# A change to a kernel

A Trainium2 kernel in raw Bass. Each change is traced through the code before it is run; then its result is given, and at the end why.

## The inputs

From the reference program:

~~~python
kernel_name = 'mk_xattn_ffn_d1_seqx_r8_371e19'
~~~

The reference program's inputs, by name, type and shape:

~~~text
x: float32 [32, 64, 128]
ctx_1024: float32 [32, 64, 128]
L0_xattn_Wq: float32 [128, 128]
L0_xattn_bq: float32 [128]
L0_xattn_Wk: float32 [128, 128]
L0_xattn_bk: float32 [128]
L0_xattn_Wv: float32 [128, 128]
L0_xattn_bv: float32 [128]
L0_ffn_gate_w: float32 [128, 8]
L0_ffn_gate_b: float32 [8]
L0_ffn_w1: float32 [8, 128, 1024]
L0_ffn_b1: float32 [8, 1024]
L0_ffn_w2: float32 [8, 512, 128]
L0_ffn_b2: float32 [8, 128]
~~~

## The kernel

This version passes the check below. Parts that the changes do not touch are left out, as marked.

~~~python
from contextlib import ExitStack
import numpy as np
import concourse.bass as bass
from concourse import mybir
F32 = mybir.dt.float32
F32R = mybir.dt.float32r
BF16 = mybir.dt.bfloat16
I32 = mybir.dt.int32
ALU = mybir.AluOpType
ACT = mybir.ActivationFunctionType
AX = mybir.AxisListType.X
P = 128
BATCH, SEQ, D = 32, 64, 128
TOK = BATCH * SEQ
NT = TOK // P
G = NT // 2
SLOTS = SEQ // 2
E = 8
FF = 512
FC = FF // P
CH = 2
XT = 256
MAX_TILES = (CH * TOK - E) // XT + E
HALVES = XT // P
AHEAD = 3
NCOL = HALVES * (MAX_TILES + AHEAD)
HOT_STARTS = (0, NT // 2, NT, CH * NT - NT // 2, CH * NT - NT // 4)
HOT_PARTS = tuple(zip(HOT_STARTS, HOT_STARTS[1:] + (CH * NT,)))
QUAD = D // 4
NEG = -3.0e38
LN_EPS = 1e-5
LOGISTIC_R, LOGISTIC_N = 3.9, 10
_W = [("ident", 128), ("fwd", 2 * 128), ("alt", 2 * 2), ("wave", 1), ("dc", 128), ("pick", 3),
# ... lines 34 to 39 left out
NCONST = _at
NFIRST = COL["inv"][0]
FROM_RE = {(0, 0, 0): (0, 1), (0, 0, 1): (2, 1), (1, 0, 0): (2, -1), (1, 0, 1): (0, 1),
           (0, 1, 0): (1, 1), (0, 1, 1): (3, 1), (1, 1, 0): (3, 1), (1, 1, 1): (1, -1)}
FROM_IM = {(0, 0, 0): (1, -1), (0, 0, 1): (3, -1), (1, 0, 0): (3, -1), (1, 0, 1): (1, 1),
           (0, 1, 0): (0, 1), (0, 1, 1): (2, 1), (1, 1, 0): (2, -1), (1, 1, 1): (0, 1)}
def constants():
# ... lines 47 to 51 left out
    def put(name, v):
        c[:, COL[name][0]:COL[name][1]] = np.asarray(v, np.float64).reshape(P, -1)
# ... lines 54 to 66 left out
    weight = np.array([cubed[0]] + [cubed[j] + np.conj(cubed[SEQ - j]) for j in range(1, SLOTS)])
    turn = weight[:, None] * np.exp(2j * np.pi * np.outer(k, s) / SEQ) / SEQ / 2
    inv = np.zeros((P, 2, 3, P))
    for b in range(4):
# ... lines 71 to 79 left out
    put("wave", np.tile(1.0 + 0.1 * wave, 2))
# ... lines 81 to 83 left out
    put("iota", np.tile(np.arange(P), (P, 1)))
    put("pcol", np.arange(P))
    put("choice", np.tile(1 + np.arange(CH * NT), (P, 1)))
    put("rev", np.tile(E - np.arange(E), (P, 1)))
    put("steps", np.tile(XT * np.arange(E), (P, 1)))
    reset = np.ones((P, E, NT))
    reset[:, :, 0] = 0
    put("reset", reset)
    put("dummy", P + CH * TOK + P * np.arange(NCOL)[None, :] + np.arange(P)[:, None])
    put("dc", np.tile(SEQ * (np.arange(P) % SLOTS == 0), (P, 1)))
    put("pick", np.eye(P)[:, :3])
# ... lines 95 to 98 left out
class Steps:
    def __init__(self, eng, sem):
        self.eng, self.sem, self.n, self.base = eng, sem, 0, 0
    def done(self, ins):
        ins.then_inc(self.sem, 1)
        self.n += 1
    def settle(self):
        self.eng.wait_ge(self.sem, self.base + self.n)
    def enter(self, at, per_body):
        self.start, self.per_body = self.n, per_body
        self.base, self.n = self.start + at * per_body, 0
    def leave(self, times):
        assert self.n == self.per_body, (self.n, self.per_body)
        self.base, self.n = 0, self.start + times * self.per_body
def build(nc, x, ctx_in, wq, bq, wk, bk, wv, bv, gate_w, gate_b, w1, b1, w2, b2, cst, nyq, out, mem_scale):
    xn_dram = nc.dram_tensor("xn_rows", [TOK, D], F32, kind="Internal").ap()
    y_rows = CH * TOK + P * NCOL
    y_dram = nc.dram_tensor("y_rows", [y_rows, D], F32, kind="Internal").ap()
    tiles = lambda ap: ap.rearrange("(t p) d -> p t d", p=P)
    x_t, ctx_t, out_t, xn_t = tiles(x), tiles(ctx_in), tiles(out), tiles(xn_dram)
    with ExitStack() as ctx:
        def sb(name, shape, dt=F32):
            return ctx.enter_context(nc.sbuf_tensor(name, shape, dt))
        def sem(name):
            return ctx.enter_context(nc.semaphore(name))
# ... lines 124 to 153 left out
        q_basis = sb("q_basis", [P, 2, 256])
        prod1 = sb("prod1", [P, 4, 256])
        half1 = sb("half1", [P, 4, 128])
        prod2 = sb("prod2", [P, 4, 256])
        half2 = sb("half2", [P, 4, 128])
        mat = sb("mat", [P, 2, 2, 64])
        mat2 = sb("mat2", [P, 2, 2, 64])
        sums = sb("sums", [P, 2, 14 * QUAD])
        q_n = sb("q_n", [BATCH, 128])
        prod_n = sb("prod_n", [BATCH, 2, 256])
# ... lines 164 to 167 left out
        logit2 = sb("logit2", [P, NT, E])
        rt = sums[:].rearrange("p a b -> p (a b)")[:, 0:6 * NT * E].rearrange("p (n t e) -> p n t e", n=6, e=E)
        hot = sb("hot", [P, CH, NT, E])
        chosen = sb("chosen", [P, E, NT])
# ... lines 172 to 186 left out
            "p (n c) -> p n c", c=NCOL)
        hot_val = shared_b[:].bitcast(BF16).rearrange("p (n a c) -> p n a c", a=2, c=NCOL)
        row = sb("row", [P, 6, NCOL])
        lists_all = sb("lists_all", [P, MAX_TILES + 2 * AHEAD, 2, HALVES], I32)
        taken, taken_a = sb("taken", [1, 2]), sb("taken_a", [1, 1])
        lists_now = sb("lists_now", [P, 2, 2, HALVES], I32)
        xg, y_sb = spec[:, 0], spec[:, 1]
        xT_hi = sb("xT_hi", [P, XT], F32R)
        xT_lo = sb("xT_lo", [P, XT], F32R)
        act, silu = prod1, prod2
        x_now = sb("x_now", [P, HALVES, D])
        y_in = xq
        xnT = res = ctx_sb
        bank = ctx.enter_context(nc.psum_tensor("bank", [P, 8, 512], F32))
        def C(name, rows=P):
            return const[0:rows, COL[name][0]:COL[name][1]]
        def sums_from(m2, s):
            n0 = m2[:, 0].rearrange("p q (c d) -> p q c d", d=QUAD)
            n1 = m2[:, 1].rearrange("p q (c d) -> p q c d", d=QUAD)
            add = s.rearrange("p (q r d) -> p q r d", q=2, d=QUAD)[:, :, 0:5:4]
            sub = s[:, 3 * QUAD:9 * QUAD].rearrange("p (q r d) -> p q r d", q=2, d=QUAD)[:, :, 0:3:2]
            return (add, n0[:, :, ::-1], n1), (sub, n0[:, ::-1, ::-1], n1[:, ::-1])
        const_in, rest_in, ctx_in_s, w_in, small_in = (sem(n) for n in ("const_in", "rest_in", "ctx_in", "w_in", "small_in"))
        x_in = [sem(f"x_in{c}") for c in range(2)]
        bias_in, b1_in, w1_hi_ready, w1_ready = (sem(n) for n in ("bias_in", "b1_in", "w1_hi_ready", "w1_ready"))
        w1_in = [sem(f"w1_in{i}") for i in range(3)]
        w2_in, nyq_in, padded = sem("w2_in"), sem("nyq_in"), sem("padded")
        w_turned, basis_ready, parts_ready, bias_ready, b1_turned, b1_ready = (
            sem(n) for n in ("w_turned", "basis_ready", "parts_ready", "bias_ready", "b1_turned", "b1_ready"))
        v_step, p_step, a_step = sem("v_step"), sem("p_step"), sem("a_step")
        var_ready, sd_ready, norm_ready, exp_ready, scale_ready = (
            sem(n) for n in ("var_ready", "sd_ready", "norm_ready", "exp_ready", "scale_ready"))
        q_ready, nyq_dft, nyq_spec, nyq_proj, nyq_q, nyq_sums = (
            sem(n) for n in ("q_ready", "nyq_dft", "nyq_spec", "nyq_proj", "nyq_q", "nyq_sums"))
        q_basis_ready = sem("q_basis_ready")
        dft_done, spec_ready, proj_done, prod1_ready, half1_ready, prod2_ready, half2_ready, sums_ready, att_done, x1_ready = (
            sem(n) for n in ("dft_done", "spec_ready", "proj_done", "prod1_ready", "half1_ready", "prod2_ready",
                             "half2_ready", "sums_ready", "att_done", "x1_ready"))
        var2_ready, sd2_ready, scale2_ready, xn_ready, xn_out, xn_turned, xnT_first, xnT_ready, gate_done = (
            sem(n) for n in ("var2_ready", "sd2_ready", "scale2_ready", "xn_ready", "xn_out", "xn_turned",
                             "xnT_first", "xnT_ready", "gate_done"))
        gap_ready, gap_exp, rowsum_ready, counted, bounds_ready, hot_hi_ready, hot_p_ready, hot_c_ready, hots_ready, listed, rows_ready = (
            sem(n) for n in ("gap_ready", "gap_exp", "rowsum_ready", "counted", "bounds_ready", "hot_hi_ready", "hot_p_ready", "hot_c_ready", "hots_ready",
                             "listed", "rows_ready"))
        gathered = [[sem(f"gathered{par}{h}") for h in range(HALVES)] for par in range(2)]
        scattered = [[sem(f"scattered{par}{h}") for h in range(HALVES)] for par in range(2)]
        x_moved, xT_turned, xT_hi_ready, xT_ready, up_done, silu_ready, act_ready, down_done, y_ready = (
            sem(n) for n in ("x_moved", "xT_turned", "xT_hi_ready", "xT_ready", "up_done", "silu_ready", "act_ready", "down_done", "y_ready"))
        lists_taken = sem("lists_taken")
        y_in_s = [sem(f"y_in{c}") for c in range(4)]
        p_ready, second_ready, res_ready, out_done = (sem(n) for n in ("p_ready", "second_ready", "res_ready", "out_done"))
        block = ctx.enter_context(nc.Block())
        @block.sync
        def _(sp):
            for c in range(2):
                sp.dma_start(x_sb[:, 8 * c:8 * c + 8, :], x_t[:, 8 * c:8 * c + 8, :]).then_inc(x_in[c], 16)
            sp.dma_start(ctx_sb[:], ctx_t).then_inc(ctx_in_s, 16)
            sp.dma_start(const[:, NFIRST:], cst[:, NFIRST:]).then_inc(rest_in, 16)
            sp.wait_ge(padded, 4)
            sp.dma_start(nyq_inv[0:BATCH, :], nyq).then_inc(nyq_in, 16)
            sp.wait_ge(small_in, 48)
            for i, (first, end) in enumerate(((0, 2), (2, 4), (4, E))):
                sp.dma_start(w1_raw[i], w1[first:end].rearrange("e d h -> d e h")).then_inc(w1_in[i], 16)
            for c in range(4):
                sp.wait_ge(xn_ready, 4 * (c + 1))
                sp.dma_start(xn_t[:, 4 * c:4 * c + 4, :], q_sb[:, 4 * c:4 * c + 4, :]).then_inc(xn_out, 16)
            sp.wait_ge(w1_ready, E)
            sp.dma_start(w2_sb[:], w2.rearrange("e (c f) d -> f (e c) d", f=P)).then_inc(w2_in, 16)
            sp.wait_ge(bounds_ready, 1)
# ... lines 256 to 269 left out
        def _(a):
# ... lines 271 to 288 left out
            def to_basis(m, table):
                for (r, ri, c), (part, sign) in table.items():
                    at = r * 128 + ri * 64 + c * QUAD
                    nc.scalar.activation(basis[:, :, m, at:at + QUAD], turned[:, :, part * QUAD:(part + 1) * QUAD],
                                         ACT.Copy, scale=float(sign)).then_inc(basis_ready, 1)
            to_basis(0, FROM_RE)
            to_basis(1, FROM_IM)
            def high_parts(i):
                a.wait_ge(w1_in[i], 16)
                for j in range(2):
                    nc.scalar.activation(w1_hi[:, 2 * i + j, :], w1_raw[i][:, j, :], ACT.Copy).then_inc(w1_hi_ready, 1)
            high_parts(0)
            a.wait_ge(scale_ready, 1)
            def normalise(tiles):
                for t in tiles:
                    nc.scalar.activation(q_sb[:, t, :], x_sb[:, t, :], ACT.Identity,
                                         bias=tok[:, 10, t:t + 1], scale=tok[:, 9, t:t + 1]).then_inc(q_ready, 1)
            def keep_spectra(g, par):
                a.wait_ge(dft_done, g + 1)
                nc.scalar.activation(spec[:, par].rearrange("p s r n -> p (s r n)"), bank[:, par, :],
                                     ACT.Copy).then_inc(spec_ready, 1)
            def keep_q(g, par):
                a.wait_ge(proj_done, g + 1)
                nc.scalar.activation(q_basis[:, par, :], bank[:, 2 + par, 0:256], ACT.Copy).then_inc(q_basis_ready, 1)
            normalise(range(0, 4))
            keep_spectra(0, 0)
# ... lines 315 to 326 left out
            a.wait_ge(w1_in[2], 16)
            with a.Fori(1, G // 2 - 1) as i:
                for par in range(2):
                    keep_q(2 * i + par, par)
# ... lines 331 to 336 left out
            def keep_xnT(b):
                a.wait_ge(xn_turned, b + 1)
                nc.scalar.activation(xnT[:, 4 * b:4 * b + 4, :].rearrange("p t n -> p (t n)"), bank[:, b, :],
                                     ACT.Copy).then_inc(xnT_first, 1)
# ... lines 341 to 359 left out
            def keep_xT_hi(n):
                a.wait_ge(xT_turned, n + 1)
                nc.scalar.activation(xT_hi[:], bank[:, 4, 0:XT], ACT.Copy).then_inc(xT_hi_ready, 1)
# ... lines 363 to 366 left out
            for e in range(E):
                with a.Fori(ends[e - 1] if e else 0, ends[e]) as t:
                    for c in range(FC):
                        a.wait_ge(up_done, FC * t + c + 1)
# ... lines 371 to 380 left out
        def _(v):
            st = Steps(v, v_step)
            def op(fn, *args, **kw):
                if st.n:
                    st.settle()
                st.done(fn(*args, **kw))
            tt, ts, stt, cp = nc.vector.tensor_tensor, nc.vector.tensor_scalar, nc.vector.scalar_tensor_tensor, nc.vector.tensor_copy
            def ln_moments(part):
                me, mo, ve, vo = (stats[:, part, j] for j in (1, 4, 2, 5))
                st.done(tt(tok[:, 0, part], me, mo, ALU.add))
                st.done(tt(tok[:, 1, part], me, mo, ALU.subtract))
                st.done(tt(tok[:, 2, part], ve, vo, ALU.add))
                st.settle()
                st.done(ts(tok[:, 0, part], tok[:, 0, part], 0.5, None, ALU.mult))
                st.done(tt(tok[:, 1, part], tok[:, 1, part], tok[:, 1, part], ALU.mult))
                op(stt, tok[:, 1, part], tok[:, 1, part], D / 4.0, tok[:, 2, part], ALU.mult, ALU.add)
                st.settle()
                st.done(ts(tok[:, 2, part], tok[:, 1, part], 1.0 / D, LN_EPS, ALU.mult, ALU.add))
                return ts(tok[:, 1, part], tok[:, 1, part], 1.0 / D, None, ALU.mult)
            def ln_rstd(part):
                st.done(nc.vector.reciprocal(tok[:, 4, part], tok[:, 3, part]))
                op(tt, tok[:, 5, part], tok[:, 4, part], tok[:, 4, part], ALU.mult)
                op(tt, tok[:, 5, part], tok[:, 5, part], tok[:, 2, part], ALU.mult)
                op(ts, tok[:, 5, part], tok[:, 5, part], -0.5, 1.5, ALU.mult, ALU.add)
                op(tt, tok[:, 4, part], tok[:, 4, part], tok[:, 5, part], ALU.mult)
# ... lines 406 to 410 left out
            for c in range(2):
                v.wait_ge(x_in[c], 16)
                for t in range(8 * c, 8 * c + 8):
                    st.done(nc.vector.bn_stats(stats[:, t, :], x_sb[:, t, :]))
            st.settle()
            ln_moments(every).then_inc(var_ready, 1)
            v.wait_ge(var_ready, 1)
            v.wait_ge(sd_ready, 2)
            ln_rstd(every)
            st.settle()
            tt(tok[:, 5, :], tok[:, 4, :], tok[:, 6, :], ALU.mult).then_inc(norm_ready, 1)
            v.wait_ge(exp_ready, 1)
            op(ts, tok[:, 8, :], tok[:, 7, :], 1.0, None, ALU.add)
            op(nc.vector.reciprocal, tok[:, 8, :], tok[:, 8, :])
            for _ in range(LOGISTIC_N):
# ... lines 426 to 429 left out
            op(stt, tok[:, 9, :], tok[:, 8, :], C("wave"), tok[:, 4, :], ALU.mult, ALU.mult)
            st.settle()
            stt(tok[:, 10, :], tok[:, 9, :], -1.0, tok[:, 0, :], ALU.mult, ALU.mult).then_inc(scale_ready, 1)
            st.done(cp(dc3[0:3, :], C("dc", 3)))
            v.wait_ge(parts_ready, 1)
            parts = bsplit[:, 2, :].rearrange("p (s d) -> p s d", s=3)
            for (r, ri, c), (part, sign) in FROM_RE.items():
                at = r * 128 + ri * 64 + c * QUAD
                ts(bbasis[0:3, :, at:at + QUAD], parts[:, :, part * QUAD:(part + 1) * QUAD], float(sign), None,
                   ALU.mult).then_inc(bias_ready, 1)
            v.wait_ge(b1_turned, 1)
            cp(b1_col[:], bank[:, 5, 0:E * 2 * FC]).then_inc(b1_ready, 1)
            v.wait_ge(rest_in, 16)
            st.done(cp(tri_b[:], C("tri")))
            st.done(cp(ones_b[:], C("ones")))
            st.done(cp(iota_b[:], C("iota")))
            st.done(cp(choice_b[:], C("choice")))
            def multiply(left, right, prod, rows=P):
                n = prod.shape[1]
                for j in range(2):
                    l = left[:, :, j * QUAD:(j + 1) * QUAD].unsqueeze(2).to_broadcast([rows, n, 4, QUAD])
                    r = right[:, 128 * j:128 * j + 128].rearrange("p (m c) -> p m c", c=QUAD).unsqueeze(
                        1).to_broadcast([rows, n, 4, QUAD])
                    o = prod[:, :, 128 * j:128 * j + 128].rearrange("p n (m c) -> p n m c", c=QUAD)
                    last = tt(o, l, r, ALU.mult)
                return last
            def combine(half, dst):
                h = half[:].rearrange("p (i q) n -> p i q n", i=2)
                st.done(tt(dst[:, :, 0, :], h[:, :, 0, 0:64], h[:, :, 1, 64:128], ALU.subtract))
                st.done(tt(dst[:, :, 1, :], h[:, :, 0, 64:128], h[:, :, 1, 0:64], ALU.add))
            def residual(g, par):
                v.wait_ge(att_done, g + 1)
                pair = bass.ds(2 * g, 2)
                tt(x1_sb[:, pair, :], x_sb[:, pair, :], bank[:, 6 + par, 0:256].rearrange("p (t d) -> p t d", t=2),
                   ALU.add).then_inc(x1_ready, 1)
            def residual_stats(g):
                v.wait_ge(x1_ready, g + 1)
                for j in range(2):
                    st.done(nc.vector.bn_stats(stats[:, bass.ds(2 * g + j, 1), :], x1_sb[:, bass.ds(2 * g + j, 1), :]))
            def finish(g, par):
                v.wait_ge(half2_ready, g + 1)
                combine(half2, mat2)
            def finish_sums(g, par):
                (o, n0, n1), (o2, m0, m1) = sums_from(mat2, sums[:, par])
                tt(o, n0, n1, ALU.add)
                tt(o2, m0, m1, ALU.subtract).then_inc(sums_ready, 1)
            def stage(g, par, residuals, has_before=True, beside=None):
                qk = bank[:, 2 + par, :].rearrange("p (s n) -> p s n", s=2)
                left = q_basis[:, par, :].rearrange("p (n d) -> p n d", n=4)
                v.wait_ge(q_basis_ready, g + 1)
                multiply(left, qk[:, 1, :], prod1).then_inc(prod1_ready, 1)
                if has_before:
                    finish(g - 1, 1 - par)
                for r, p in residuals:
                    residual(r, p)
                if has_before:
                    st.settle()
                    finish_sums(g - 1, 1 - par)
                if beside:
                    beside()
                v.wait_ge(half1_ready, g + 1)
                combine(half1, mat)
                for r, p in residuals:
                    residual_stats(r)
                st.settle()
                multiply(mat[:].rearrange("p i q d -> p (i q) d"), bank[:, 4 + par, 0:256], prod2).then_inc(prod2_ready, 1)
            STAGE_STEPS = 2 + 2 + 2
            stage(0, 0, [], has_before=False)
            stage(1, 1, [])
            def combine_n(dst):
                st.done(tt(half_n[:], prod_n[:, :, 0:128], prod_n[:, :, 128:256], ALU.add))
                st.settle()
                tt(dst[:, 0, :], half_n[:, 0, 0:64], half_n[:, 1, 64:128], ALU.subtract).then_inc(nyq_sums, 1)
                tt(dst[:, 1, :], half_n[:, 0, 64:128], half_n[:, 1, 0:64], ALU.add).then_inc(nyq_sums, 1)
            v.wait_ge(nyq_q, 1)
            st.done(multiply(q_n[:].rearrange("p (n d) -> p n d", n=2), bank[0:BATCH, 6, 256:512], prod_n, BATCH))
            st.settle()
            combine_n(mat_n)
            def nyquist_v():
                v.wait_ge(nyq_sums, 2)
                st.done(multiply(mat_n, bank[0:BATCH, 7, 128:384], prod_n, BATCH))
            stage(2, 0, [], beside=nyquist_v)
            st.settle()
            combine_n(sums_n[0:BATCH])
            v.wait_ge(w1_ready, 2)
            stage(3, 1, [(0, 0), (1, 1)])
            with v.Fori(2, G // 2) as i:
                st.enter(i - 2, 2 * STAGE_STEPS)
                for par in range(2):
                    g = 2 * i + par
                    stage(g, par, [(g - 2, par)])
                st.leave(G // 2 - 2)
            first = slice(0, NT - 4)
            rest = slice(NT - 4, NT)
            st.settle()
            ln_moments(first).then_inc(var2_ready, 1)
            finish(G - 1, 1)
            st.settle()
            finish_sums(G - 1, 1)
            def scale2(part, n):
                v.wait_ge(var2_ready, n)
                v.wait_ge(sd2_ready, n)
                ln_rstd(part)
                st.settle()
                stt(tok[:, 10, part], tok[:, 4, part], -1.0, tok[:, 0, part], ALU.mult, ALU.mult).then_inc(scale2_ready, 1)
            scale2(first, 1)
            residual(G - 2, 0)
            residual_stats(G - 2)
            residual(G - 1, 1)
            residual_stats(G - 1)
            st.settle()
            ln_moments(rest).then_inc(var2_ready, 1)
            scale2(rest, 2)
            def keep_xnT(b):
                v.wait_ge(xn_turned, b + 1)
                cp(xnT[:, 4 * b:4 * b + 4, :].rearrange("p t n -> p (t n)"), bank[:, b, :]).then_inc(xnT_ready, 1)
            keep_xnT(2)
            HALF = NT // 2
            wide = lambda ap: ap.unsqueeze(2).to_broadcast([P, HALF, E])
            rev = C("rev").unsqueeze(1).to_broadcast([P, HALF, E])
            v.wait_ge(small_in, 48)
            def choose(part, src, best, onehot):
                op(nc.vector.tensor_reduce, best, src, AX, ALU.max)
                op(tt, rt[:, 0, part], src, wide(best), ALU.is_equal)
                op(tt, rt[:, 1, part], rt[:, 0, part], rev, ALU.mult)
                op(nc.vector.tensor_reduce, tok[:, 14, part], rt[:, 1, part], AX, ALU.max)
                op(tt, onehot, rev, wide(tok[:, 14, part]), ALU.is_equal)
            for n, part in enumerate((slice(0, HALF), slice(HALF, NT))):
                v.wait_ge(gate_done, part.stop)
                op(tt, logit[:, part], bank[:, 4 + n, part.start * E:part.stop * E].rearrange("p (t e) -> p t e", e=E),
                   gb_sb[:].to_broadcast([P, HALF, E]), ALU.add)
                choose(part, logit[:, part], tok[:, 11, part], hot[:, 0, part])
                op(stt, logit2[:, part], hot[:, 0, part], NEG, logit[:, part], ALU.mult, ALU.add)
                if n == 0:
                    keep_xnT(3)
                choose(part, logit2[:, part], tok[:, 15, part], hot[:, 1, part])
            st.settle()
            by_e = lambda ap: ap.rearrange("p t e -> p e t")
            st.done(tt(chosen[:], by_e(hot[:, 0]), by_e(hot[:, 1]), ALU.add))
            tt(tok[:, 12, :], tok[:, 15, :], tok[:, 11, :], ALU.subtract).then_inc(gap_ready, 1)
            op(nc.vector.tensor_tensor_scan, ranks[:].rearrange("p e t -> p (e t)"), C("reset"),
               chosen[:].rearrange("p e t -> p (e t)"), 0.0, ALU.mult, ALU.add)
            st.settle()
            cp(rowsum[:], ranks[:, :, NT - 1]).then_inc(rowsum_ready, 1)
            v.wait_ge(counted, 1)
# ... lines 575 to 577 left out
            op(nc.vector.tensor_reduce, ex[:, 1, :], ex2[:], AX, ALU.add)
            op(ts, ex[:, 1, :], ex[:, 1, :], 1.0, None, ALU.max)
            op(nc.vector.tensor_tensor_scan, ex[:, 2, :], C("ones")[:, 0:E], ex[:, 1, :], 0.0, ALU.mult, ALU.add)
            op(tt, ex[:, 3, :], ex[:, 2, :], ex[:, 1, :], ALU.subtract)
            cp(bounds[:], ex[:, 2, :]).then_inc(bounds_ready, 1)
            op(stt, ex[:, 4, :], ex[:, 3, :], float(XT), bank[:, 3, 0:E], ALU.mult, ALU.add)
            op(tt, slot_e[:], ranks[:], chosen[:], ALU.subtract)
            op(tt, slot_e[:], slot_e[:], ex[:, 4, :].unsqueeze(2).to_broadcast([P, E, NT]), ALU.add)
            st.settle()
            for j in range(CH):
                st.done(tt(rt[:, 2 + j], hot[:, j], slot_e[:].rearrange("p e t -> p t e"), ALU.mult))
            st.settle()
            for j in range(CH):
                st.done(nc.vector.tensor_reduce(slot[:, j * NT:(j + 1) * NT], rt[:, 2 + j], AX, ALU.add))
            op(cp, slot_i[:, 0, :], slot[:])
            st.settle()
            st.done(ts(slot_i[:, 1, :], slot_i[:, 0, :], 7, None, ALU.logical_shift_right))
            st.done(ts(slot_i[:, 2, :], slot_i[:, 0, :], P - 1, None, ALU.bitwise_and))
            op(cp, slot_f[:], slot_i[:, 1:3, :])
            st.settle()
            for j in range(CH):
                n = slice(j * NT, (j + 1) * NT)
# ... lines 600 to 611 left out
            op(ts, row[:, 3, :], row[:, 0, :], float(P + TOK), float(-TOK), ALU.is_ge, ALU.mult)
            st.done(ts(row[:, 1, :], row[:, 0, :], 0.0, None, ALU.is_equal))
            op(stt, row[:, 4, :], row[:, 0, :], float(-P), row[:, 3, :], ALU.add, ALU.add)
            st.done(tt(row[:, 2, :], row[:, 1, :], C("dummy"), ALU.mult))
            st.settle()
            ts(lists_all[:, 0:MAX_TILES + AHEAD, 0, :], by_tile(row[:, 4, :]), 0.0, None, ALU.max).then_inc(rows_ready, 1)
            op(tt, row[:, 2, :], row[:, 2, :], row[:, 0, :], ALU.add)
            st.settle()
            ts(lists_all[:, AHEAD:, 1, :], by_tile(row[:, 2, :]), float(-P), None, ALU.add).then_inc(rows_ready, 1)
            v.wait_ge(gap_exp, 1)
            op(ts, tok[:, 5, :], tok[:, 13, :], 1.0, None, ALU.add)
            op(nc.vector.reciprocal, tok[:, 6, :], tok[:, 5, :])
            st.settle()
            tt(tok[:, 7, :], tok[:, 13, :], tok[:, 6, :], ALU.mult).then_inc(p_ready, 1)
            def keep_xT(n):
                v.wait_ge(xT_hi_ready, n + 1)
                tt(xT_lo[:], bank[:, 4, 0:XT], xT_hi[:].bitcast(F32), ALU.subtract).then_inc(xT_ready, 1)
            def move_x(n):
                cp(x_now[:], xg[:, bass.ds(n % 2, 1)].rearrange("p o h d -> p (o h) d")).then_inc(x_moved, 1)
# ... lines 631 to 640 left out
            for e in range(E):
                with v.Fori(ends[e - 1] if e else 0, ends[e]) as t:
                    v.wait_ge(down_done, t + 1)
                    for c in range(FC):
# ... lines 645 to 657 left out
                    move_x(t + 2)
            st.settle()
            for c in range(4):
                v.wait_ge(y_in_s[c], 32)
                four = slice(4 * c, 4 * c + 4)
                for t in range(4 * c, 4 * c + 4):
                    st.done(stt(res[:, t, :], y_in[:, 0, t, :], tok[:, 6, t:t + 1], x1_sb[:, t, :], ALU.mult, ALU.add))
                st.settle()
                v.wait_ge(second_ready, 4 * c + 4)
                tt(res[:, four, :], res[:, four, :], y_in[:, 1, four, :], ALU.add).then_inc(res_ready, 1)
        @block.gpsimd
        def _(p):
            st = Steps(p, p_step)
            tt = nc.gpsimd.tensor_tensor
            p.wait_ge(bias_in, 48)
            p.wait_ge(const_in, 16)
            flat = bias3[:, :, :].rearrange("p s d -> p (s d)")
            copy = nc.gpsimd.tensor_copy
            pick = lambda i: C("pick", 3)[:, i:i + 1].to_broadcast([3, 3 * D])
            def chain(fn, *args):
                if st.n:
                    st.settle()
                st.done(fn(*args))
            chain(copy, bhalf[:, 0, :], flat)
            chain(tt, bsplit[:, 0, :], flat, bhalf[:, 0, :], ALU.subtract)
            chain(copy, bhalf[:, 1, :], bsplit[:, 0, :])
            chain(tt, bsplit[:, 1, :], bsplit[:, 0, :], bhalf[:, 1, :], ALU.subtract)
            chain(tt, bsplit[:, 0, :], bhalf[:, 0, :], pick(0), ALU.mult)
            chain(tt, bsplit[:, 2, :], bhalf[:, 1, :], pick(1), ALU.mult)
            chain(tt, bsplit[:, 3, :], bsplit[:, 1, :], pick(2), ALU.mult)
            chain(tt, bsplit[:, 0, :], bsplit[:, 0, :], bsplit[:, 2, :], ALU.add)
            st.settle()
            tt(bsplit[:, 2, :], bsplit[:, 0, :], bsplit[:, 3, :], ALU.add).then_inc(parts_ready, 1)
            def low_parts(experts):
                for e in experts:
                    i = min(e // 2, 2)
                    p.wait_ge(w1_in[i], 16)
                    p.wait_ge(w1_hi_ready, e + 1)
                    tt(w1_lo[:, e, :], w1_raw[i][:, e - 2 * i, :], w1_hi[:, e, :].bitcast(F32), ALU.subtract).then_inc(w1_ready, 1)
            low_parts(range(2))
            def add_halves(g):
                p.wait_ge(prod1_ready, g + 1)
                tt(half1[:], prod1[:, :, 0:128], prod1[:, :, 128:256], ALU.add).then_inc(half1_ready, 1)
                p.wait_ge(prod2_ready, g + 1)
                tt(half2[:], prod2[:, :, 0:128], prod2[:, :, 128:256], ALU.add).then_inc(half2_ready, 1)
            add_halves(0)
            add_halves(1)
            with p.Fori(2, G) as g:
                add_halves(g)
            low_parts(range(2, E))
            for n, (par, h) in enumerate((par, h) for par, h in ((0, 0), (0, 1), (1, 0), (1, 1), (1, 0), (1, 1))):
                at = CH * TOK + P * HALVES * MAX_TILES + 32 * n
                p.dma_start(y_dram[at:at + 32], const[0:32, 0:D]).then_inc(scattered[par][h], 16)
            for j in range(CH):
                n = slice(j * NT, (j + 1) * NT)
                p.wait_ge(hot_hi_ready, j + 1)
                tt(hot_val[:, n, 1, :], hot_hi[:, n], choice_b[:, n].unsqueeze(2).to_broadcast([P, NT, NCOL]),
                   ALU.mult).then_inc(hot_c_ready, 1)
            p.wait_ge(rows_ready, 1)
            p.wait_ge(bounds_ready, 1)
            last = p.value_load(bounds[0:1, E - 1:E], min_val=E, max_val=MAX_TILES)
            def take_waits(cell):
                tt(taken[:, cell:cell + 1], C("pcol", 1), C("pcol", 1), ALU.add)
            def gather(par, offsets):
                for h in range(HALVES):
                    nc.gpsimd.indirect_dma_start(
                        out=xg[:, par, h, :], out_offset=None, in_=xn_dram,
                        in_offset=bass.IndirectOffsetOnAxis(ap=offsets[:, h:h + 1], axis=0)).then_inc(gathered[par][h], 16)
            def take_lists(t, par, pair):
                p.wait_ge(x_moved, t + 2)
                for h in range(HALVES):
                    p.wait_ge(scattered[par][h], 16 * pair + 16 * (1 + par))
                nc.gpsimd.tensor_copy(lists_now[:, par], lists_all[:, bass.ds(t + AHEAD, 1)].rearrange(
                    "p o k h -> p (o k) h")).then_inc(lists_taken, 1)
                p.wait_ge(lists_taken, t + 1)
            def scatter(t, par):
                p.wait_ge(y_ready, t + 2)
                take_waits(1)
                for h in range(HALVES):
                    nc.gpsimd.indirect_dma_start(
                        out=y_dram, out_offset=bass.IndirectOffsetOnAxis(ap=lists_now[:, par, 1, h:h + 1], axis=0),
                        in_=y_sb[:, par, h, :], in_offset=None).then_inc(scattered[par][h], 16)
            p.wait_ge(xn_out, 64)
            gather(0, lists_all[:, 0, 0])
# ... lines 742 to 744 left out
            p.wait_ge(rows_ready, 2)
            with p.Fori(0, last // 2) as i:
                for par in range(2):
                    t = 2 * i + par
# ... lines 749 to 751 left out
                    scatter(t, par)
            with p.If(last % 2 == 1):
                take_lists(last - 1, 0, last // 2)
                scatter(last - 1, 0)
        @block.tensor
        def _(pe):
            pe.sem_inc(act_ready, FC)
            pe.sem_inc(down_done, 1)
            pe.sem_inc(y_ready, 1)
            mm, tr = nc.tensor.matmul, nc.tensor.transpose
            ident = C("ident")
# ... lines 763 to 769 left out
            def nyquist(s, src, tiles):
                for t in tiles:
                    if s == 0:
                        pe.wait_ge(q_ready, t + 1)
                    last = mm(bank[:, 7, s * BATCH + 2 * t:s * BATCH + 2 * t + 2], src[:, t, :],
                              C("alt")[:, 2 * s:2 * s + 2], start=True, stop=True, skip_group_check=True)
                return last
            pe.wait_ge(ctx_in_s, 16)
            nyquist(1, ctx_sb, range(NT))
            def dft(g):
                if g >= 2:
                    pe.wait_ge(spec_ready, g - 1)
                y = bank[:, g % 2, :].rearrange("p (s r n) -> p s r n", s=2, r=2)
                for s, src in ((1, ctx_sb), (0, q_sb)):
                    if s == 0:
                        pe.wait_ge(q_ready, 2 * g + 2)
                    for j in range(2):
                        last = mm(y[:, s, :, 64 * j:64 * j + 64], src[:, 2 * g + j, :],
                                  C("fwd")[:, 128 * s:128 * s + 128].rearrange("p (r n) -> p r n", r=2), start=True, stop=True)
                last.then_inc(dft_done, 1)
            def project(g):
                if g >= 2:
                    pe.wait_ge(prod2_ready, g - 1)
                pe.wait_ge(spec_ready, g + 1)
                par = g % 2
                mm(bank[:, 2 + par, :], dc3[:], bbasis[:, 0:2, :].rearrange("p s d -> p (s d)"), start=True, stop=False,
                   skip_group_check=True)
                mm(bank[:, 4 + par, 0:256], dc3[:], bbasis[:, 2, :], start=True, stop=False, skip_group_check=True)
                for i in range(3):
                    dst = bank[:, 2 + par, 256 * i:256 * i + 256] if i < 2 else bank[:, 4 + par, 0:256]
                    src = spec[:, par, min(i, 1)]
                    mm(dst, src[:, 0], basis[:, i, 0, :], start=False, stop=False, skip_group_check=True)
                    last = mm(dst, src[:, 1], basis[:, i, 1, :], start=False, stop=True, skip_group_check=True)
                last.then_inc(proj_done, 1)
            def inverse(g):
                pe.wait_ge(sums_ready, g + 1)
                if g >= 2:
                    pe.wait_ge(x1_ready, g - 1)
                s = sums[:, g % 2, :].rearrange("p (n d) -> p n d", d=QUAD)
                inv = C("inv").rearrange("p (j m n) -> p j m n", j=2, m=3)
                for j in range(2):
                    at = bank[:, 6 + g % 2, 128 * j:128 * j + 128]
                    o = at.rearrange("p (q d) -> p q d", q=4)
                    mm(at, inv[:, j, 0], sums[:, g % 2, 4 * QUAD:8 * QUAD], start=True, stop=False, skip_group_check=True)
                    mm(o[:, 0:3:2], inv[:, j, 1], s[:, 3:12:8][:, ::-1], start=False, stop=False, skip_group_check=True)
                    mm(o[:, 1:4:2], inv[:, j, 2], s[:, 0:9:8][:, ::-1], start=False, stop=False, skip_group_check=True)
                    last = mm(o, nyq_inv[:, (2 * g + j) * P:(2 * g + j + 1) * P],
                              sums_n[:].rearrange("p q (c d) -> p c q d", d=QUAD), start=False, stop=True, skip_group_check=True)
                last.then_inc(att_done, 1)
            dft(0)
            nyquist(0, q_sb, range(0, 4))
            pe.wait_ge(basis_ready, 16)
            pe.wait_ge(bias_ready, 8)
            project(0)
            dft(1)
            nyquist(0, q_sb, range(4, 8))
            pe.wait_ge(b1_ready, 1)
            project(1)
            dft(2)
            nyquist(0, q_sb, range(8, NT)).then_inc(nyq_dft, 1)
            pe.wait_ge(nyq_spec, 1)
            for i in range(3):
                dst = bank[0:BATCH, 6, 256 * i:256 * i + 256] if i < 2 else bank[0:BATCH, 7, 128:384]
                n = 256 if i else 128
                last = mm(dst[:, 0:n], spec_n[:, min(i, 1), :], basis[:, i, 0, 0:n], start=True, stop=True)
            last.then_inc(nyq_proj, 1)
            pe.wait_ge(rest_in, 16)
            pe.wait_ge(nyq_in, 16)
            for g in range(1, G):
                if g + 1 < G:
# ... lines 840 to 848 left out
            pe.wait_ge(small_in, 48)
            pe.wait_ge(prod2_ready, G)
            def turn_xn(tiles):
                for t in tiles:
                    pe.wait_ge(xn_ready, t + 1)
                    last = tr(bank[:, t // 4, (t % 4) * P:(t % 4 + 1) * P], q_sb[:, t, :], ident)
                    if t % 4 == 3:
                        last.then_inc(xn_turned, 1)
            def gate(tiles):
                for t in tiles:
                    if t < NT // 2:
                        pe.wait_ge(xnT_first, t // 4 + 1)
                    else:
                        pe.wait_ge(xnT_ready, t // 4 - 1)
                    mm(bank[:, 4 + t // (NT // 2), t * E:(t + 1) * E], xnT[:, t, :], gw_sb[:], start=True, stop=True).then_inc(gate_done, 1)
            turn_xn(range(0, 8))
            gate(range(0, 3))
# ... lines 866 to 869 left out
            pe.wait_ge(rowsum_ready, 1)
            mm(bank[:, 3, 0:E], tri_b[:], rowsum[:], start=True, stop=True)
            mm(bank[:, 3, E:2 * E], ones_b[:], rowsum[:], start=True, stop=True).then_inc(counted, 1)
            pe.wait_ge(bounds_ready, 1)
            ends = [pe.value_load(bounds[0:1, e:e + 1], min_val=e + 1, max_val=MAX_TILES) for e in range(E)]
# ... lines 875 to 883 left out
            def turn_x():
                for h in range(HALVES):
                    last = tr(bank[:, 4, h * P:(h + 1) * P], x_now[:, h, :], ident)
                last.then_inc(xT_turned, 1)
            def keep_warm(times):
                for _ in range(times):
                    mm(bank[:, 0, 0:256], ident, C("fwd"), start=True, stop=True)
            keep_warm(8)
            pe.wait_ge(x_moved, 1)
# ... lines 893 to 896 left out
            for e in range(E):
                with pe.Fori(ends[e - 1] if e else 0, ends[e]) as t:
                    pe.wait_ge(xT_ready, t + 1)
                    for c in range(FC):
                        pe.wait_ge(act_ready, FC * t + c + 1)
                        for part in range(2):
                            dst = bank[:, c, part * XT:(part + 1) * XT]
                            cols = slice(part * FF + c * P, part * FF + (c + 1) * P)
                            mm(dst, w1_hi[:, e, cols], xT_hi[:], start=True, stop=False)
                            mm(dst, w1_hi[:, e, cols], xT_lo[:], start=False, stop=False)
                            last = mm(dst, w1_lo[:, e, cols], xT_hi[:], start=False, stop=True)
                        last.then_inc(up_done, 1)
                    pe.wait_ge(x_moved, t + 2)
# ... lines 910 to 917 left out
_INS = ["x", "ctx_1024", "L0_xattn_Wq", "L0_xattn_bq", "L0_xattn_Wk", "L0_xattn_bk", "L0_xattn_Wv", "L0_xattn_bv",
        "L0_ffn_gate_w", "L0_ffn_gate_b", "L0_ffn_w1", "L0_ffn_b1", "L0_ffn_w2", "L0_ffn_b2"]
def kernel(**inputs):
    import concourse.bacc as bacc
    from concourse.bass_utils import run_bass_kernel_spmd as run
    nc = bacc.Bacc("TRN2", target_bir_lowering=False, num_devices=1)
    arrays, args = {}, []
    for name in _INS:
# ... lines 926 to 929 left out
        args.append(nc.dram_tensor(f"in_{name}", arr.shape, mybir.dt.from_np(arr.dtype), kind="ExternalInput").ap())
    cst, nyq, mem_scale = constants()
    for name, arr in (("const_table", cst), ("const_nyquist", nyq)):
        arrays[name] = arr
        args.append(nc.dram_tensor(name, arr.shape, F32, kind="ExternalInput").ap())
    out = nc.dram_tensor("out_0", (TOK, D), F32, kind="ExternalOutput").ap()
# ... lines 936 to 939 left out
~~~

## The check

Each version is built for the chip and then run in the instruction-level simulator with its race detector on. The run must end, and the outputs must be finite and agree with the reference within bounds. A version can fail by a data race, a semaphore race, a deadlock, NaN or inf, wrong values, a read of memory that it has not written, or a refusal by the build. The simulator fills memory that was never written with NaN and refuses most reads of bytes that still belong to an earlier tile.

## Change 1, to the kernel above

~~~diff
--- before.py
+++ after.py
@@ -218,7 +218,7 @@
             sem(n) for n in ("var_ready", "sd_ready", "norm_ready", "exp_ready", "scale_ready"))
         q_ready, nyq_dft, nyq_spec, nyq_proj, nyq_q, nyq_sums = (
             sem(n) for n in ("q_ready", "nyq_dft", "nyq_spec", "nyq_proj", "nyq_q", "nyq_sums"))
-        q_basis_ready = sem("q_basis_ready")
+        q_basis_ready, last_sums = sem("q_basis_ready"), sem("last_sums")
         dft_done, spec_ready, proj_done, prod1_ready, half1_ready, prod2_ready, half2_ready, sums_ready, att_done, x1_ready = (
             sem(n) for n in ("dft_done", "spec_ready", "proj_done", "prod1_ready", "half1_ready", "prod2_ready",
                              "half2_ready", "sums_ready", "att_done", "x1_ready"))
@@ -466,35 +466,28 @@
                 v.wait_ge(x1_ready, g + 1)
                 for j in range(2):
                     st.done(nc.vector.bn_stats(stats[:, bass.ds(2 * g + j, 1), :], x1_sb[:, bass.ds(2 * g + j, 1), :]))
-            def finish(g, par):
-                v.wait_ge(half2_ready, g + 1)
-                combine(half2, mat2)
-            def finish_sums(g, par):
-                (o, n0, n1), (o2, m0, m1) = sums_from(mat2, sums[:, par])
-                tt(o, n0, n1, ALU.add)
-                tt(o2, m0, m1, ALU.subtract).then_inc(sums_ready, 1)
-            def stage(g, par, residuals, has_before=True, beside=None):
+            def add_halves(prod, half):
+                st.done(tt(half[:], prod[:, :, 0:128], prod[:, :, 128:256], ALU.add))
+            def stage(g, par, residuals, beside=None):
                 qk = bank[:, 2 + par, :].rearrange("p (s n) -> p s n", s=2)
                 left = q_basis[:, par, :].rearrange("p (n d) -> p n d", n=4)
                 v.wait_ge(q_basis_ready, g + 1)
                 multiply(left, qk[:, 1, :], prod1).then_inc(prod1_ready, 1)
-                if has_before:
-                    finish(g - 1, 1 - par)
                 for r, p in residuals:
                     residual(r, p)
-                if has_before:
-                    st.settle()
-                    finish_sums(g - 1, 1 - par)
+                v.wait_ge(prod1_ready, g + 1)
+                add_halves(prod1, half1)
+                for r, p in residuals:
+                    residual_stats(r)
                 if beside:
                     beside()
-                v.wait_ge(half1_ready, g + 1)
+                st.settle()
                 combine(half1, mat)
-                for r, p in residuals:
-                    residual_stats(r)
                 st.settle()
+                if g:
+                    v.wait_ge(half2_ready, g)
                 multiply(mat[:].rearrange("p i q d -> p (i q) d"), bank[:, 4 + par, 0:256], prod2).then_inc(prod2_ready, 1)
-            STAGE_STEPS = 2 + 2 + 2
-            stage(0, 0, [], has_before=False)
+            stage(0, 0, [])
             stage(1, 1, [])
             def combine_n(dst):
                 st.done(tt(half_n[:], prod_n[:, :, 0:128], prod_n[:, :, 128:256], ALU.add))
@@ -513,19 +506,20 @@
             combine_n(sums_n[0:BATCH])
             v.wait_ge(w1_ready, 2)
             stage(3, 1, [(0, 0), (1, 1)])
-            with v.Fori(2, G // 2) as i:
-                st.enter(i - 2, 2 * STAGE_STEPS)
-                for par in range(2):
-                    g = 2 * i + par
-                    stage(g, par, [(g - 2, par)])
-                st.leave(G // 2 - 2)
+            for g in range(4, G):
+                stage(g, g % 2, [(g - 2, g % 2)])
             first = slice(0, NT - 4)
             rest = slice(NT - 4, NT)
             st.settle()
             ln_moments(first).then_inc(var2_ready, 1)
-            finish(G - 1, 1)
-            st.settle()
-            finish_sums(G - 1, 1)
+            v.wait_ge(prod2_ready, G)
+            add_halves(prod2, half1)
+            st.settle()
+            combine(half1, mat)
+            st.settle()
+            (o, n0, n1), (o2, m0, m1) = sums_from(mat, sums[:, 1])
+            tt(o, n0, n1, ALU.add).then_inc(last_sums, 1)
+            tt(o2, m0, m1, ALU.subtract).then_inc(last_sums, 1)
             def scale2(part, n):
                 v.wait_ge(var2_ready, n)
                 v.wait_ge(sd2_ready, n)
@@ -695,15 +689,22 @@
                     p.wait_ge(w1_hi_ready, e + 1)
                     tt(w1_lo[:, e, :], w1_raw[i][:, e - 2 * i, :], w1_hi[:, e, :].bitcast(F32), ALU.subtract).then_inc(w1_ready, 1)
             low_parts(range(2))
-            def add_halves(g):
-                p.wait_ge(prod1_ready, g + 1)
-                tt(half1[:], prod1[:, :, 0:128], prod1[:, :, 128:256], ALU.add).then_inc(half1_ready, 1)
+            def finish(g, par):
+                h = half2[:].rearrange("p (i q) n -> p i q n", i=2)
                 p.wait_ge(prod2_ready, g + 1)
                 tt(half2[:], prod2[:, :, 0:128], prod2[:, :, 128:256], ALU.add).then_inc(half2_ready, 1)
-            add_halves(0)
-            add_halves(1)
-            with p.Fori(2, G) as g:
-                add_halves(g)
+                p.wait_ge(half2_ready, g + 1)
+                st.done(tt(mat2[:, :, 0, :], h[:, :, 0, 0:64], h[:, :, 1, 64:128], ALU.subtract))
+                st.done(tt(mat2[:, :, 1, :], h[:, :, 0, 64:128], h[:, :, 1, 0:64], ALU.add))
+                st.settle()
+                if g >= 2:
+                    p.wait_ge(att_done, g - 1)
+                (o, n0, n1), (o2, m0, m1) = sums_from(mat2, sums[:, par])
+                st.done(tt(o, n0, n1, ALU.add))
+                tt(o2, m0, m1, ALU.subtract).then_inc(sums_ready, 1)
+                st.settle()
+            for g in range(G - 1):
+                finish(g, g % 2)
             low_parts(range(2, E))
             for n, (par, h) in enumerate((par, h) for par, h in ((0, 0), (0, 1), (1, 0), (1, 1), (1, 0), (1, 1))):
                 at = CH * TOK + P * HALVES * MAX_TILES + 32 * n
@@ -802,7 +803,10 @@
                     last = mm(dst, src[:, 1], basis[:, i, 1, :], start=False, stop=True, skip_group_check=True)
                 last.then_inc(proj_done, 1)
             def inverse(g):
-                pe.wait_ge(sums_ready, g + 1)
+                if g < G - 1:
+                    pe.wait_ge(sums_ready, g + 1)
+                else:
+                    pe.wait_ge(last_sums, 2)
                 if g >= 2:
                     pe.wait_ge(x1_ready, g - 1)
                 s = sums[:, g % 2, :].rearrange("p (n d) -> p n d", d=QUAD)
~~~

### Trace

1. Hunks in order.
 - Semaphore `last_sums` is created.
 - Vector: `finish`/`finish_sums` go. `add_halves(prod, half)` on Vector writes half1 from prod1. `stage` is reordered, waits `half2_ready` at g before writing prod2, and loses `half1_ready`.
 - Vector: the `Fori` with `STAGE_STEPS` becomes an unrolled loop for g = 4..7. The tail computes g = 7 from prod2 through half1, mat and `sums[:, 1]`, with two increments of `last_sums`.
 - Pool: `finish(g, par)` for g = 0..6 writes half2, mat2 and `sums[:, par]`. It uses p_step, `half2_ready`, `att_done` and `sums_ready`.
 - TensorE: `inverse(7)` waits `last_sums` 2; the others wait `sums_ready` g+1.

2. Constants: NT = 2048/128 = 16, G = 8. Old trips were i = 2, 3 with par 0, 1, so g = 4..7. `range(4, G)` gives the same g, with `g % 2` equal to par. `st.enter`/`st.leave` vanish with the loop, so `base` stays 0 and n runs on. A settle then waits for the plain running count.

3. Is the Vector chain in stage g synchronised? `multiply(... prod1).then_inc(prod1_ready, 1)` is followed by `v.wait_ge(prod1_ready, g + 1)`, then `add_halves(prod1, half1)`. Both halves of prod1 are on Vector, a strict FIFO, and only the second increments. The wait on the second also covers the first, which started before it and whose pipe drained. half1 is written with `st.done`. `st.settle()` stands before `combine(half1, mat)`, and another before the multiply that reads mat. The RAW dependencies are closed.

4. Reuse on Vector. Prod1 of stage g+1 overwrites what `add_halves` of g read, which was settled before combine(g). Half1 of g+1 overwrites what combine(g) read, settled before the prod2 multiply. Mat of g+1 overwrites what multiply(g) read; that multiply precedes the waited prod1_ready g+2 in the same FIFO. All closed.

5. Prod2 is shared with Pool. For g = 1, `v.wait_ge(half2_ready, g)` needs 1, raised by Pool's half2 instruction of finish(0) after it has read prod2. For g = 4 it needs 4, from finish(3). For g = 7 it needs 7, from finish(6), the last trip of `range(G - 1)`. The count ends at exactly 7. Only Pool increments the semaphore, so no other increment can meet the wait.

6. Pool finish(g): `p.wait_ge(prod2_ready, g + 1)`, then half2, then `p.wait_ge(half2_ready, g + 1)` before mat2 reads it. Two counted mat2 writes are settled before sums. Half2 of g+1 overwrites what the mat2 instructions read, already settled. Does mat2 of g+1 overwrite what the uncounted `tt(o2, ...)` is still reading? Before it stands the wait on half2_ready g+2, an increment of a later Pool instruction. The Trainium skill (GPSIMD Engine Reference) says core k serves partitions 16k..16k+15 and moves on after its own share, and completion needs all eight cores. So no core can report that later instruction before ending its share of `tt(o2, ...)`, and the wait closes it.

7. Does TensorE see both sums writes? `st.done(tt(o, ...))` raises p_step, while only o2 raises `sums_ready`. TensorE waits only `sums_ready`. The regions are disjoint: of 14 QUAD blocks, o takes 0, 4, 7, 11 and o2 takes 3, 5, 6, 8. So the question is whether completion of o2 implies completion of o. The TensorE page of the Trainium skill calls GPSIMD strict FIFO per Q7, and the GPSIMD page makes completion the drained writes of all cores. No core can report o2 before ending its share of o. The order stands on the chip; the detector's treatment of Pool is the residual risk. The closing settle covers o for Pool itself.

8. Sums reuse: does Pool overwrite while inverse(g-2) reads? For g >= 2, `p.wait_ge(att_done, g - 1)`: g = 2 needs 1, which is inverse(0); g = 6 needs 5, inverse(4), which read slot 0. The counts fit. Slot 1 for g = 7 is written by Vector. Stage 7 ran `residual(5, 1)`, waiting att_done 6, so inverse(5) has finished, and with it Pool's write of g = 5. Closed.

9. Tail: `v.wait_ge(prod2_ready, G)` is 8 after stages 0..7. It also orders the stage 7 read of mat ahead of the tail's combine. half1 and mat have the shapes of half2 and mat2, so the algebra is that of the old `finish`. Both writes increment `last_sums`, total 2, the value waited. `ln_moments(first)` covers tiles 0..11, that is g = 0..5, whose stats are done by stage 7 and settled.

10. Deadlock? Vector stage 3 waits att_done 2: inverse(1) needs sums_ready 2, finish(1), prod2_ready 2, stage 1. Done earlier. Stage 7's half2_ready 7 needs finish(6) to start, hence finish(5) to end, which needs att_done 4. inverse(3) needs sums_ready 4 and x1_ready 2, both from earlier stages. inverse(6) needs x1_ready 5, from stage 6. inverse(7) needs x1_ready 6, from stage 7. TensorE's loop order in lines 840 to 848 is left out. For each g the old code gave sums(g-1) during stage g; the new one can give it after prod2(g-1) without waiting for stage g, so inverses need no later Vector work than before. No cycle appears.

11. Nyquist. `beside()` runs after `add_halves` and waits nyq_sums 2. Prod_n was last read by the half_n instruction, settled. inverse(0) reads sums_n, which is complete only after stage 2, while the old sums_ready 1 already came in stage 1. So the old sums_ready count could not have ordered it; the wait itself lies in the left-out lines and is untouched.

12. Banks: the diff adds no PSUM operand. Pool touches only half2, mat2, prod2 and sums, all SBUF. Residual reads of banks 6/7 keep att_done and x1_ready. Reads of banks 2..5 end with prod2_ready, which `project` waits on.

13. Pool operand rules: float32 add/subtract, at most three free dimensions `[2, 2, 32]`, reversed by `[::-1]` inside the row. Partitions stay in dim 0. The Trainium skill names no ban on negative steps for Pool. `mat2[:, :, 0, :]` and `h[:, :, 0, 0:64]` match as [128, 2, 64].

14. Aliases: `rt` lies over sums. Vector writes it after residual(7), whose att_done 8 follows inverse(6) and inverse(7), so all writes and reads of sums are over. `silu = prod2` and `act = prod1` are used only in the expert loop, after Vector settled its tail reads and Pool gave half2_ready 7. `low_parts(range(2, E))` keeps its place behind the Pool work. `half1_ready` has no printed waiter left.

15. Weighing: no fault followed from the printed lines. The riskiest new access is TensorE's read in inverse(g) of the Pool-written `o` blocks. It is closed by `tt(o2, m0, m1, ALU.subtract).then_inc(sums_ready, 1)` in per-core order. A smaller risk is the reversed patterns on Pool. The forecast is a pass, with a data race as the alternative.

Verdict before the run: it passes the check (chance of passing: 83 in 100).

### Result

The version passed the check. It also gave the right result on a Trainium2 chip.

## Why change 1 passed

A near version failed with a semaphore race:

~~~text
SemaphoreRace: DVE (I-895) increments semaphore 145:sums_ready from 7 to 8 and is not ordered after PE (I-2305)'s wait for it >= 7, which can be met by Pool (I-1878) (incremented it to 7) and also by this update: on hardware the wait may pass after either.
~~~

From that version to this one:

~~~diff
--- before.py
+++ after.py
@@ -219,5 +219,5 @@
         q_ready, nyq_dft, nyq_spec, nyq_proj, nyq_q, nyq_sums = (
             sem(n) for n in ("q_ready", "nyq_dft", "nyq_spec", "nyq_proj", "nyq_q", "nyq_sums"))
-        q_basis_ready = sem("q_basis_ready")
+        q_basis_ready, last_sums = sem("q_basis_ready"), sem("last_sums")
         dft_done, spec_ready, proj_done, prod1_ready, half1_ready, prod2_ready, half2_ready, sums_ready, att_done, x1_ready = (
             sem(n) for n in ("dft_done", "spec_ready", "proj_done", "prod1_ready", "half1_ready", "prod2_ready",
@@ -519,8 +519,6 @@
             st.settle()
             (o, n0, n1), (o2, m0, m1) = sums_from(mat, sums[:, 1])
-            st.done(tt(o, n0, n1, ALU.add))
-            st.done(tt(o2, m0, m1, ALU.subtract))
-            st.settle()
-            v.sem_inc(sums_ready, 1)
+            tt(o, n0, n1, ALU.add).then_inc(last_sums, 1)
+            tt(o2, m0, m1, ALU.subtract).then_inc(last_sums, 1)
             def scale2(part, n):
                 v.wait_ge(var2_ready, n)
@@ -806,5 +804,8 @@
                 last.then_inc(proj_done, 1)
             def inverse(g):
-                pe.wait_ge(sums_ready, g + 1)
+                if g < G - 1:
+                    pe.wait_ge(sums_ready, g + 1)
+                else:
+                    pe.wait_ge(last_sums, 2)
                 if g >= 2:
                     pe.wait_ge(x1_ready, g - 1)
~~~

The easiest break was the wait in `inverse(6)`. Pool now raises `sums_ready` for g = 0..6, while Vector computes the last sums. Vector's tail runs after `half2_ready` 7 and `prod2_ready` 8. Pool raises `half2_ready` before it writes the sums of g = 6, so nothing makes Vector wait for them.

In the near version Vector ended with `v.sem_inc(sums_ready, 1)`. The message names it: DVE raises `sums_ready` and is not ordered after PE's wait for >= 7, which Pool's increment or this one can meet. Were Vector's first, PE could read `sums[:, 0]` before Pool had finished it (that order was not run).

The passing version gives Vector its own semaphore: both `tt` calls carry `.then_inc(last_sums, 1)`, and PE uses `pe.wait_ge(last_sums, 2)` for g = 7 alone. `sums_ready` then has one raiser, Pool, and stops at 7; `last_sums` has one raiser, Vector, and both its increments are needed for 2. In the kernel before the change Vector alone raised `sums_ready`, in queue order. The deciding rule is this: an increment that could also meet a wait must be ordered after that wait or after the increments that the wait counted.

The trace in hindsight. Steps 7 and 9 come nearest: they find one raiser for each count, "only o2 raises `sums_ready`" and "Both writes increment `last_sums`, total 2". Neither asks why g = 7 needs its own semaphore; step 5 tests for a single raiser only on `half2_ready`. So the risk that decides the near version was never tested. The single wait on o2 in step 7 and the reversed Pool patterns in step 13 were accepted by build and simulator, and the chip's result was right; one right chip result does not prove the order. Step 10 leaves TensorE's loop order open, step 11 the Nyquist wait, and step 14 relies on unprinted uses of `act` and `silu`; the pass shows no deadlock there.

To carry over. When part of a producer's work moves to another engine, list who raises each counting semaphore; where two engines raise one, check that each later increment is ordered, for every wait for a lower value that it could meet, after that wait or after the increments that the wait counted.
